# A change to a kernel

A Trainium2 kernel in Tile for eight cores. Each change is traced through the code before it is run; then its result is given, and at the end why.

## The inputs

From the reference program:

~~~python
kernel_name = 'mk_adj_preln_d1_adj_r2_5dbf74'
_drawn_inputs = setup_float32
def setup_float32(seed: int=0):
    np.random.seed(seed)
    _w = jnp.asarray
    def _rec_inputs():
        import jax
        import jax.numpy as jnp
        _gk = jax.random.key(0)
        x = 7.22e-05 + 1 * jax.random.normal(jax.random.fold_in(_gk, 1), (32, 256, 256), jnp.float32)
        _a = jax.random.bernoulli(jax.random.fold_in(_gk, 2), 0.0625, (256, 256))
        _a = jnp.logical_or(_a, jnp.swapaxes(_a, -1, -2))
        _a = jnp.logical_or(_a, jnp.eye(256, dtype=bool))
        _af = _a.astype(jnp.float32)
        _af = _af * jax.random.uniform(jax.random.fold_in(_gk, 3), (256, 256), jnp.float32, 0.05, 0.00390622)
        adj = _af
        return (x, adj)
    x, adj = _rec_inputs()
    def _L0_gnn_setup():
        import jax, jax.numpy as jnp
        import numpy as np
        B, N, D, T = (64, 128, 256, 3)
        def _lin(v, W, b):
            return jnp.einsum('...i,oi->...o', v, W) + b
        key = jax.random.key(0)
        ks = jax.random.split(key, 12)
        s2 = 1.0 / np.sqrt(2 * D)
        s1 = 1.0 / np.sqrt(D)
        return {'x': jax.random.normal(ks[0], (B, N, D), jnp.float32), 'in_mat': jax.random.uniform(ks[1], (N, N), jnp.float32) / N, 'out_mat': jax.random.uniform(ks[2], (N, N), jnp.float32) / N, 'w3_w': jax.random.normal(ks[3], (D, 2 * D), jnp.float32) * s2, 'w3_b': jnp.zeros((D,), jnp.float32), 'u3_w': jax.random.normal(ks[4], (D, D), jnp.float32) * s1, 'u3_b': jnp.zeros((D,), jnp.float32), 'w4_w': jax.random.normal(ks[5], (D, 2 * D), jnp.float32) * s2, 'w4_b': jnp.zeros((D,), jnp.float32), 'w5_w': jax.random.normal(ks[6], (D, 2 * D), jnp.float32) * s2, 'w5_b': jnp.zeros((D,), jnp.float32), 'u5_w': jax.random.normal(ks[7], (D, D), jnp.float32) * s1, 'u5_b': jnp.zeros((D,), jnp.float32)}
    _L0_gnn_all = _L0_gnn_setup()
    _L0_gnn_in = {k: v for k, v in _L0_gnn_all.items() if k in ('w3_w', 'w3_b', 'u3_w', 'u3_b', 'w4_w', 'w4_b', 'w5_w', 'w5_b', 'u5_w', 'u5_b')}
    del _L0_gnn_all
    return {'x': x, 'adj': adj, 'L0_gnn_w3_w': _L0_gnn_in['w3_w'], 'L0_gnn_w3_b': _L0_gnn_in['w3_b'], 'L0_gnn_u3_w': _L0_gnn_in['u3_w'], 'L0_gnn_u3_b': _L0_gnn_in['u3_b'], 'L0_gnn_w4_w': _L0_gnn_in['w4_w'], 'L0_gnn_w4_b': _L0_gnn_in['w4_b'], 'L0_gnn_w5_w': _L0_gnn_in['w5_w'], 'L0_gnn_w5_b': _L0_gnn_in['w5_b'], 'L0_gnn_u5_w': _L0_gnn_in['u5_w'], 'L0_gnn_u5_b': _L0_gnn_in['u5_b']}
def setup_float32(seed=0):
    import zlib
    import numpy as np
    out = dict(_drawn_inputs(seed))
    spreads = {'L0_gnn_w3_b': (0.0, 0.417),
     'L0_gnn_u3_b': (0.0, 0.345),
     'L0_gnn_w4_b': (0.0, 0.8),
     'L0_gnn_w5_b': (0.0, 0.1),
     'L0_gnn_u5_b': (0.0, 0.1)}
    factors = {}
    for name, (base, spread) in spreads.items():
        noise = np.random.default_rng([zlib.crc32(name.encode()), seed]).standard_normal(out[name].shape)
        drawn = base * np.exp(spread * noise) if base else spread * noise
        out[name] = jnp.asarray(drawn.astype(out[name].dtype))
    for name, factor in factors.items():
        out[name] = (out[name] * factor).astype(out[name].dtype)
    return out
def setup_inputs():
    return {k: jnp.asarray(v).astype(jnp.bfloat16) for k, v in setup_float32(0).items()}
~~~

## The kernel

This version passes the check below.

~~~python
import concourse.bass as bass
import concourse.tile as tile
from concourse import mybir
from concourse.libnrt import PhysicalAddress, get_dma_mask_from_physical, logical_to_physical_core_id
from concourse.masks import make_identity
BF = mybir.dt.bfloat16
F32 = mybir.dt.float32
ACT = mybir.ActivationFunctionType
ALU = mybir.AluOpType
NB = 4
ORDER = [(0, 0), (1, 0), (0, 1), (1, 1), (2, 0), (0, 2), (3, 0), (1, 2), (2, 1), (3, 1), (2, 2), (3, 2)]
LAST = 2
def input_shard_spec():
    return {"x": (("core_a", "core_b", "hbm"), None, None)}
def kernel(tc, ins, outs):
    nc = tc.nc
    x, adj, out = ins["x"], ins["adj"], outs[0]
    w3, w4, w5 = ins["L0_gnn_w3_w"], ins["L0_gnn_w4_w"], ins["L0_gnn_w5_w"]
    u3, u5 = ins["L0_gnn_u3_w"], ins["L0_gnn_u5_w"]
    xr = x.rearrange("b (p t) d -> b p t d", t=2)
    outr = out.rearrange("(r b) (p t) d -> r b p (t d)", r=8, t=2)
    with (
        tc.sbuf_pool(name="const", bufs=1) as cp,
        tc.sbuf_pool(name="work", bufs=4) as wp,
        tc.psum_pool(name="ps", bufs=2) as pp,
    ):
        recv = [cp.tile([128, 8, 512], BF, name=f"recv{b}") for b in range(NB)]
        mine = [cp.tile([128, 2, 256], BF, name=f"mine{b}") for b in range(NB)]
        with tc.collective(replica_groups=[list(range(8))], shared_outs=[r[:] for r in recv], sems=NB) as cc:
            xt = [cp.tile([128, 2, 256], BF, name=f"xt{b}") for b in range(NB)]
            adj_sb = cp.tile([128, 2, 256], BF, name="adj_sb")
            wz = cp.tile([128, 512], BF, name="wz")
            nc.vector.memset(wz[:].bitcast(mybir.dt.uint32), 0)
            nc.sync.dma_start(out=xt[0][:], in_=xr[0])
            nc.sync.dma_start(out=adj_sb[:], in_=adj.rearrange("(p t) m -> p t m", t=2))
            def load_w(w, name, n):
                t = cp.tile([128, 2, n], BF, name=name)
                nc.sync.dma_start(out=t[:], in_=w.rearrange("(t p) i -> p t i", p=128))
                return t
            w4_sb = load_w(w4, "w4_sb", 512)
            u3_sb = load_w(u3, "u3_sb", 256)
            nc.sync.dma_start(out=xt[1][:], in_=xr[1])
            w5_sb = load_w(w5, "w5_sb", 512)
            w3_sb = load_w(w3, "w3_sb", 512)
            u5_sb = load_w(u5, "u5_sb", 256)
            bias_bf = cp.tile([128, 5, 2], BF, name="bias_bf")
            for k, nm in enumerate(["w4_b", "u3_b", "w3_b", "w5_b", "u5_b"]):
                nc.sync.dma_start(out=bias_bf[:, k, :], in_=ins["L0_gnn_" + nm].rearrange("(t p) -> p t", p=128))
            nc.sync.dma_start(out=xt[2][:], in_=xr[2])
            nc.sync.dma_start(out=xt[3][:], in_=xr[3])
            ident = cp.tile([128, 128], BF, name="ident")
            make_identity(nc, ident[:])
            mhalf = cp.tile([128, 2], F32, name="mhalf")
            nc.gpsimd.memset(mhalf[:], -0.5)
            warm = cp.tile([128, 1], BF, name="warm")
            nc.scalar.activation(out=warm[:], in_=wz[:, 0:1], func=ACT.Sigmoid)
            pw = pp.tile([128, 512], F32, tag="hv", name="ps_warm")
            for k in range(9):
                nc.tensor.matmul(pw[:], lhsT=wz[:, 0:128], rhs=wz[:], start=(k == 0), stop=(k == 8))
            h_tok = [None] * NB
            hT = [None] * NB
            def layernorm(b):
                st = wp.tile([128, 2, 6], F32, tag="st", name="st")
                mv = wp.tile([128, 2, 2], F32, tag="mv", name="mv")
                for k in range(2):
                    nc.vector.bn_stats(out=st[:, k, :], in_=xt[b][:, k, :])
                for k in range(2):
                    nc.vector.bn_aggr(out=mv[:, k, :], in_=st[:, k, :])
                vr = wp.tile([128, 2], F32, tag="vr", name="vr")
                nc.gpsimd.tensor_scalar(out=vr[:], in0=mv[:, :, 1], scalar1=1e-5, scalar2=None, op0=ALU.add)
                rs = wp.tile([128, 2], F32, tag="rs", name="rs")
                nc.gpsimd.tensor_tensor(out=rs[:], in0=vr[:], in1=mhalf[:], op=ALU.pow)
                y = wp.tile([128, 2, 256], BF, tag="y", name="y")
                h = wp.tile([128, 2, 256], BF, tag="h_tok", name="h_tok")
                for k in range(2):
                    nc.vector.tensor_scalar(out=y[:, k, :], in0=xt[b][:, k, :], scalar1=mv[:, k, 0:1], scalar2=0.0,
                                            op0=ALU.subtract, op1=ALU.max)
                for k in range(2):
                    nc.vector.tensor_scalar(out=h[:, k, :], in0=y[:, k, :], scalar1=rs[:, k:k + 1], scalar2=None, op0=ALU.mult)
                h_tok[b] = h
            def h0T(b):
                h = h_tok[b]
                ht = wp.tile([128, 2, 256], BF, tag="hT", name="hT", bufs=8)
                ps = pp.tile([128, 2, 256], BF, tag="tr", name="ps_tr0")
                for dt in range(2):
                    for k in range(2):
                        nc.tensor.transpose(ps[:, dt, k * 128:(k + 1) * 128], h[:, k, dt * 128:(dt + 1) * 128], ident[:])
                nc.vector.tensor_copy(out=ht[:], in_=ps[:])
                hT[b] = ht
            def wprep(name, src, copy):
                t = cp.tile([128, 2, 256], BF, name=name)
                ps = pp.tile([128, 2, 256], BF, tag="tr", name="ps_w")
                for it in range(2):
                    for ot in range(2):
                        nc.tensor.transpose(ps[:, it, ot * 128:(ot + 1) * 128], src[:, ot, it * 128:(it + 1) * 128], ident[:])
                copy(out=t[:], in_=ps[:])
                return t
            adjT = cp.tile([128, 2, 256], BF, name="adjT")
            ps = pp.tile([128, 2, 256], BF, tag="tr", name="ps_adj")
            for mt in range(2):
                for nt in range(2):
                    nc.tensor.transpose(ps[:, mt, nt * 128:(nt + 1) * 128], adj_sb[:, nt, mt::2], ident[:])
            nc.scalar.copy(out=adjT[:], in_=ps[:])
            layernorm(0)
            h0T(0)
            u3T = wprep("u3T", u3_sb, nc.scalar.copy)
            w4s = cp.tile([128, 2, 256], BF, name="w4s")
            nc.vector.tensor_add(w4s[:], w4_sb[:, :, 0:256], w4_sb[:, :, 256:512])
            w4T = wprep("w4T", w4s, nc.scalar.copy)
            layernorm(1)
            w5s = cp.tile([128, 2, 256], BF, name="w5s")
            nc.vector.tensor_add(w5s[:], w5_sb[:, :, 0:256], w5_sb[:, :, 256:512])
            w5T = wprep("w5T", w5s, nc.scalar.copy)
            s4 = cp.tile([128, 2, 256], F32, name="s4")
            nc.gpsimd.tensor_add(s4[:], w4_sb[:, :, 0:256], w4_sb[:, :, 256:512])
            s3 = cp.tile([128, 2, 256], F32, name="s3")
            nc.gpsimd.tensor_add(s3[:], w3_sb[:, :, 0:256], w3_sb[:, :, 256:512])
            wd = cp.tile([128, 2, 256], BF, name="wd")
            nc.gpsimd.tensor_sub(wd[:], s3[:], s4[:])
            u5T = wprep("u5T", u5_sb, nc.scalar.copy)
            wdT = wprep("wdT", wd, nc.scalar.copy)
            bias = cp.tile([128, 3, 2], F32, name="bias")
            nc.vector.tensor_add(bias[:, 0, :], bias_bf[:, 0, :], bias_bf[:, 1, :])
            nc.vector.tensor_add(bias[:, 1, :], bias_bf[:, 2, :], bias_bf[:, 1, :])
            nc.vector.tensor_add(bias[:, 2, :], bias_bf[:, 3, :], bias_bf[:, 4, :])
            br, bz, bh = (bias[:, k, :] for k in range(3))
            def proj(ps, w, rhs, first):
                for ot in range(2):
                    for it in range(2):
                        nc.tensor.matmul(ps[:, ot, :], lhsT=w[:, it, ot * 128:(ot + 1) * 128], rhs=rhs[:, it, :],
                                         start=(first and ot == 0 and it == 0), stop=(ot == 1 and it == 1), skip_group_check=True)
            def iteration(b, t):
                h, ht = h_tok[b], hT[b]
                aT = wp.tile([128, 2, 256], BF, tag="aT", name="aT")
                ps = pp.tile([128, 2, 256], F32, tag="a", name="ps_a")
                for dt in range(2):
                    for mt in range(2):
                        nc.tensor.matmul(ps[:, dt, :], lhsT=h[:, mt, dt * 128:(dt + 1) * 128], rhs=adjT[:, mt, :],
                                         start=(dt == 0 and mt == 0), stop=(dt == 1 and mt == 1), skip_group_check=True)
                nc.vector.tensor_copy(out=aT[:], in_=ps[:])
                r = wp.tile([128, 2, 256], BF, tag="r", name="r")
                z = wp.tile([128, 2, 256], BF, tag="z", name="z")
                rh = wp.tile([128, 2, 256], BF, tag="rh", name="rh")
                hv = wp.tile([128, 2, 256], BF, tag="hv", name="hv")
                prz = pp.tile([128, 2, 256], F32, tag="rz", name="ps_rz")
                proj(prz, u3T, ht, True)
                proj(prz, w4T, aT, False)
                for ot in range(2):
                    nc.scalar.activation(out=r[:, ot, :], in_=prz[:, ot, :], func=ACT.Sigmoid, bias=br[:, ot:ot + 1])
                nc.vector.tensor_mul(rh[:], r[:], ht[:])
                phv = pp.tile([128, 2, 256], F32, tag="hv", name="ps_hv")
                proj(phv, w5T, aT, True)
                proj(prz, wdT, aT, False)
                for ot in range(2):
                    nc.scalar.activation(out=z[:, ot, :], in_=prz[:, ot, :], func=ACT.Sigmoid, bias=bz[:, ot:ot + 1])
                proj(phv, u5T, rh, False)
                for ot in range(2):
                    nc.scalar.activation(out=hv[:, ot, :], in_=phv[:, ot, :], func=ACT.Tanh, bias=bh[:, ot:ot + 1])
                hn = wp.tile([128, 2, 256], BF, tag="hT", name="hTn", bufs=8)
                d = wp.tile([128, 2, 256], BF, tag="d", name="d")
                e = wp.tile([128, 2, 256], BF, tag="e", name="e")
                nc.vector.tensor_sub(d[:], hv[:], ht[:])
                nc.vector.tensor_mul(e[:], d[:], z[:])
                nc.vector.tensor_add(hn[:], e[:], ht[:])
                hT[b] = hn
                ps = pp.tile([128, 2, 256], BF, tag="tr", name="ps_tr")
                for k in range(2):
                    for dt in range(2):
                        nc.tensor.transpose(ps[:, k, dt * 128:(dt + 1) * 128], hn[:, dt, k * 128:(k + 1) * 128], ident[:])
                if t != LAST:
                    hk = wp.tile([128, 2, 256], BF, tag="h_tok", name="h_tokn")
                    nc.vector.tensor_copy(out=hk[:], in_=ps[:])
                    h_tok[b] = hk
                else:
                    nc.vector.tensor_add(mine[b][:], ps[:], xt[b][:])
            def ship(b):
                for arm in tc.SwitchCoreId([mybir.EngineType.Pool, mybir.EngineType.SP]):
                    me = arm.logical % 8
                    node = arm.node_id_4
                    phys0 = logical_to_physical_core_id(arm.logical - me, node)
                    if me:
                        pa = PhysicalAddress.from_phys(phys0, node_id=node)
                        cc.remote_dma(recv[b][:, me, :], mine[b][:], remote_sem=cc.sems[b], pid=pa.pnc, routing_id=pa.rid,
                                      dma_engine_mask=get_dma_mask_from_physical(int(arm) % 128, phys0))
                    else:
                        total = 0
                        for r in range(1, 8):
                            pr = logical_to_physical_core_id(arm.logical + r, node)
                            total += bin(get_dma_mask_from_physical(pr, phys0)).count("1")
                        if b == 0:
                            cc.wait_entry_barrier(synchronizes=[recv[b][:]])
                        cc.wait_inc(cc.sems[b], total, acquire=[recv[b][:]])
                        nc.sync.dma_start(out=outr[0, b], in_=mine[b][:])
                        nc.sync.dma_start(out=outr[1:8, b].rearrange("r p f -> p r f"), in_=recv[b][:, 1:8, :])
            for b, t in ORDER:
                if t == 0:
                    if b >= 2:
                        layernorm(b)
                    if b >= 1:
                        h0T(b)
                iteration(b, t)
            for b in range(NB):
                ship(b)
~~~

## The check

Each version is built for the chip and then run in the instruction-level simulator with its race detector on. The run must end, and the outputs must be finite and agree with the reference within bounds. A version can fail by a data race, a semaphore race, a deadlock, NaN or inf, wrong values, a read of memory that it has not written, or a refusal by the build. The simulator fills memory that was never written with NaN and refuses most reads of bytes that still belong to an earlier tile. Tile gives a tile its slot at its first write; tiles of one tag take their slots in the order in which the code first writes them, while other ready work may be reordered; a deadlock over slots is found when the kernel is built.

## Change 1, to the kernel above

~~~diff
--- before.py
+++ after.py
@@ -66,10 +66,8 @@
                     nc.vector.bn_stats(out=st[:, k, :], in_=xt[b][:, k, :])
                 for k in range(2):
                     nc.vector.bn_aggr(out=mv[:, k, :], in_=st[:, k, :])
-                vr = wp.tile([128, 2], F32, tag="vr", name="vr")
-                nc.gpsimd.tensor_scalar(out=vr[:], in0=mv[:, :, 1], scalar1=1e-5, scalar2=None, op0=ALU.add)
                 rs = wp.tile([128, 2], F32, tag="rs", name="rs")
-                nc.gpsimd.tensor_tensor(out=rs[:], in0=vr[:], in1=mhalf[:], op=ALU.pow)
+                nc.gpsimd.tensor_scalar(out=rs[:], in0=mv[:, :, 1], scalar1=1e-5, scalar2=-0.5, op0=ALU.add, op1=ALU.pow)
                 y = wp.tile([128, 2, 256], BF, tag="y", name="y")
                 h = wp.tile([128, 2, 256], BF, tag="h_tok", name="h_tok")
                 for k in range(2):
~~~

### Trace

1. The diff has one hunk, in `layernorm`. It removes the tile `vr` (tag `vr`, pool `work`, [128, 2] F32, bufs 4) and its write `nc.gpsimd.tensor_scalar(... scalar1=1e-5, scalar2=None, op0=ALU.add)`. It removes the read of `mhalf` in `nc.gpsimd.tensor_tensor(out=rs[:], in0=vr[:], in1=mhalf[:], op=ALU.pow)`. It adds one gpsimd `tensor_scalar` from `mv[:, :, 1]` into `rs`, with `op0=ALU.add`, `op1=ALU.pow`, `scalar2=-0.5`. No PSUM bank, semaphore or index changes.

2. Operand shapes. `mv` is [128, 2, 2] F32; `mv[:, :, 1]` is [128, 2] with an element step of 2, or 8 bytes. The output `rs[:]` is [128, 2] F32. The removed instruction read the identical access pattern on the same engine into the same shape, so shape and dtype agree. Partitions come from dim 0 alone, 128 of them starting at 0. Both memories are SBUF, so the rule that GpSimd cannot reach PSUM is not touched.

3. Is the two-op form with immediates legal? The kernel already issues `nc.vector.tensor_scalar` with two ops, `op0=ALU.subtract, op1=ALU.max`, but on VectorE. On gpsimd, the passing code shows `tensor_scalar` with one op, and `ALU.pow` only through `tensor_tensor`. The new line combines both: `tensor_scalar` as an instruction on Pool, and pow as an ALU op on Pool. `1e-5` and `-0.5` are Python floats, hence fp32 immediates, and the data are F32. The Trainium skill does not say whether Pool accepts pow as the second op of `tensor_scalar`. The printed lines show the instruction and the op each accepted on this engine; whether the pair is refused stays a residual risk.

4. Values. Before: vr = var + 1e-5, then rs = vr to the power -0.5, elementwise with `mhalf` equal to -0.5. After: (var + 1e-5) to the power -0.5, with op0 applied first and op1 to its result. The order of operands matters: `in0 pow scalar2`, with no reverse flag given, has the base as data and the exponent as scalar, matching `in0=vr, in1=mhalf`. For x drawn near unit variance, var is about 1 and rs about 1. The intermediate was F32 in SBUF and is now internal; the Trainium skill gives fp32 for the ordinary elementwise path on GpSimd. Any difference lies in the last bits, far below the bf16 rounding of `h`.

5. Is the base ever negative or zero? Variance from `bn_aggr` is non-negative, and 1e-5 is added first, so the power is finite. Had op1 preceded op0 the result would be var to the -0.5 plus 1e-5, still about 1; the named order excludes that anyway.

6. Ordering. Writers of `mv[:, :, 1]` are the two VectorE `bn_aggr` instructions, k = 0 and 1. Each writes `mv[:, k, :]`, so both halves are written before the gpsimd read; Tile tracks this read-after-write and places the wait. The readers of `rs` are `rs[:, k:k + 1]` in the multiply on VectorE, ordered by Tile after the gpsimd write. The former chain had two Pool instructions, vr then rs, over the same partitions; its internal dependency goes away with no other wait depending on it.

7. Slots. `layernorm` runs for b = 0, 1 before the loop, then b = 2 at ORDER entry 4 and b = 3 at entry 6: four calls. Tag `rs` has 4 slots, so its first write at calls 0 through 3 takes slots 0 through 3 with no reuse. The same holds for `mv`, `st` and `y`. Tag `h_tok` gains no write and loses none. Removing tag `vr` only frees space.

8. What becomes of `mhalf`? `nc.gpsimd.memset(mhalf[:], -0.5)` still writes it, and nothing reads it now. Its tile is in `const` with bufs 1 under its own tag, so no later tile waits for that slot. A written tile with no reader leaves only a memset and creates no unwritten read.

9. Neighbours on Pool: `make_identity` and the memset before, `tensor_add` into `s4`, `s3` and `wd` after. None shares bytes with `rs` or `mv`. In `ship`, the remote path under `SwitchCoreId` is unchanged.

10. Weighing: ordering, slots and values close on the code. The riskiest new access is the fused read of `mv[:, :, 1]` with pow as `op1` on gpsimd; its data are closed by `bn_aggr(out=mv[:, k, :], ...)` for both k, its legality only by each half having run on that engine. The forecast is a pass, with a build refusal of the fused pow as the main remaining danger.

Verdict before the run: it passes the check (chance of passing: 85 in 100).

### Result

The version was refused by the build.

~~~text
AssertionError: tensor_scalar on nc.gpsimd: op0=add and op1=pow must each be one of bypass, add, subtract, mult, max, min, is_equal, is_gt, is_ge, is_le, is_lt, the Pool engine's TENSOR_SCALAR op set (neuron-cc: NCC_IXCG966 "Instruction engine check failed (Pool)"; a bit-vector op pair is a Vector-engine-only form there, NCC_IBIR766). not_equal and the bit-vector ops run on nc.vector.tensor_scalar; divide, pow, mod and abs_max on neither engine's tensor_scalar
~~~

## Why change 1 failed

Another version passed the same check. Against the failing version:

~~~diff
--- before.py
+++ after.py
@@ -66,8 +66,10 @@
                     nc.vector.bn_stats(out=st[:, k, :], in_=xt[b][:, k, :])
                 for k in range(2):
                     nc.vector.bn_aggr(out=mv[:, k, :], in_=st[:, k, :])
+                vr = wp.tile([128, 2], F32, tag="vr", name="vr")
+                nc.gpsimd.tensor_scalar(out=vr[:], in0=mv[:, :, 1], scalar1=1e-5, scalar2=None, op0=ALU.add)
                 rs = wp.tile([128, 2], F32, tag="rs", name="rs")
-                nc.gpsimd.tensor_scalar(out=rs[:], in0=mv[:, :, 1], scalar1=1e-5, scalar2=-0.5, op0=ALU.add, op1=ALU.pow)
+                nc.gpsimd.tensor_tensor(out=rs[:], in0=vr[:], in1=mhalf[:], op=ALU.pow)
                 y = wp.tile([128, 2, 256], BF, tag="y", name="y")
                 h = wp.tile([128, 2, 256], BF, tag="h_tok", name="h_tok")
                 for k in range(2):
@@ -197,5 +199,25 @@
                     if b >= 1:
                         h0T(b)
                 iteration(b, t)
+            ta=cp.tile([128,256],BF,name='ta'); tb=cp.tile([128,256],BF,name='tb'); tcc=cp.tile([128,256],BF,name='tcc'); td=cp.tile([128,256],BF,name='td')
+            te=cp.tile([128,256],BF,name='te')
+            with tc.manual_schedule():
+                nc.vector.memset(ta[:],0.0)
+                nc.vector.memset(tb[:],0.0)
+                nc.vector.scalar_tensor_tensor(out=tcc[:],in0=ta[:],scalar=1.0,in1=tb[:],op0=ALU.subtract,op1=ALU.mult)
+                nc.vector.tensor_scalar(out=td[:],in0=ta[:],scalar1=1.0,scalar2=None,op0=ALU.subtract)
+                nc.vector.tensor_mul(te[:],td[:],tb[:])
+                nc.gpsimd.tensor_mul(te[:],td[:],tb[:])
+                pz=pp.tile([128,512],F32,tag='a',name='pz')
+                nc.tensor.matmul(pz[:],lhsT=wz[:,0:128],rhs=wz[:],start=True,stop=True)
+                nc.scalar.copy(out=ta[:],in_=pz[:,0:256])
+                nc.vector.tensor_copy(out=tb[:],in_=pz[:,0:256])
+                nc.scalar.activation(out=ta[:,0:128],in_=pz[:,0:128],func=ACT.Tanh)
+                nc.scalar.activation(out=ta[:,0:128],in_=ta[:,0:128],func=ACT.Tanh)
+                nc.scalar.activation(out=ta[:,0:256],in_=tb[:,0:256],func=ACT.Tanh)
+                nc.scalar.copy(out=ta[:],in_=pz[:,0:512].rearrange('p (a b)->p a b',a=2)[:,:,0:128])
+                nc.vector.tensor_mul(te[:].rearrange('p (a b)->p a b',a=2),td[:].rearrange('p (a b)->p a b',a=2),tb[:].rearrange('p (a b)->p a b',a=2))
+                nc.vector.tensor_mul(te[:,0:128],td[:,0:128],tb[:,0:128])
+                nc.vector.tensor_mul(te[:,0:256],td[:,0:256],tb[:,0:256])
             for b in range(NB):
                 ship(b)
~~~

The change folds two Pool instructions into one: `nc.gpsimd.tensor_scalar(out=rs[:], in0=mv[:, :, 1], scalar1=1e-5, scalar2=-0.5, op0=ALU.add, op1=ALU.pow)`. The build asserts that both `op0` and `op1` of a `tensor_scalar` on `nc.gpsimd` come from a list of eleven: bypass, add, subtract, mult, max, min and five comparisons. `ALU.add` is in the list and `ALU.pow` is not, so the instruction is refused as it is built. The operands, shapes and waits play no part in the message.

The deciding rule comes from the message alone, which adds that pow runs on neither engine's `tensor_scalar`.

Hunk 1 of the repair brings back `vr`, the one-op `tensor_scalar` with `op0=ALU.add`, and `nc.gpsimd.tensor_tensor(out=rs[:], in0=vr[:], in1=mhalf[:], op=ALU.pow)`. That is a cure and does not merely silence the check: pow returns to an instruction form the builder accepts, with -0.5 supplied as the tensor `mhalf`, and the same value is computed. In the first passing kernel `add` and `pow` stood too, but pow only as the op of a `tensor_tensor`, which is what protected it. Hunk 2 adds scratch instructions after the loop; none is a `tensor_scalar` on `nc.gpsimd` and none uses pow, so it has no part in the cure.

On a chip. The build refuses this version, so no program exists and nothing reaches a chip.

The trace in hindsight. Step 3 went to the right instruction and asked the right question, whether "Pool accepts pow as the second op of `tensor_scalar`", then left it as a residual risk: "The printed lines show the instruction and the op each accepted on this engine". That sentence is true, but the forecast of 85 in 100 leaned on an op accepted in one instruction on an engine being accepted in another, as step 10's "its legality only by each half having run on that engine" shows. The printed kernel shows pow on Pool only in `tensor_tensor`, beside a full tensor `mhalf` filled with -0.5 by `nc.gpsimd.memset(mhalf[:], -0.5)`. Building a constant tensor where an immediate would do, with a one-op `tensor_scalar` directly before it, was a printed hint that the fused form might not exist. The op list itself is a builder rule, so the hint could raise the odds of a refusal but not prove it.

Step 10 named this refusal as the main remaining danger, yet the forecast ranked it below a pass. Steps 2 and 4 to 9 do not bear on the refusal; their slot count of four `layernorm` calls and the `mhalf` remark agree with the code. Step 9 has one slip without effect: it gives `tensor_add` as the writer of `wd`, which the code writes with `nc.gpsimd.tensor_sub`.

To carry over. When a change moves an ALU op such as `pow` from `tensor_tensor` into `tensor_scalar`, check that op against the op set of that instruction on that engine; acceptance in one form says nothing of the other.
